# A change to a kernel

A Trainium2 kernel in raw Bass. Each change is traced through the code before it is run; then its result is given, and at the end why.

## The inputs

From the reference program:

~~~python
kernel_name = 'mk_rec_standalone_d1_rec_r8_82b683'
~~~

The reference program's inputs, by name, type and shape:

~~~text
r_x_num: float32 [512, 13]
r_x_cat: int32 [512, 26]
L0_rec_bias: float32 [1]
L0_rec_w_num: float32 [13, 1]
L0_rec_lin_cat: float32 [26, 12500, 1]
L0_rec_v_num: float32 [13, 64]
L0_rec_v_cat: float32 [26, 12500, 64]
L0_rec_W1: float32 [1677, 1024]
L0_rec_b1: float32 [1024]
L0_rec_W2: float32 [1024, 512]
L0_rec_b2: float32 [512]
L0_rec_W3: float32 [512, 256]
L0_rec_b3: float32 [256]
L0_rec_Wo: float32 [256, 1]
L0_rec_bo: float32 [1]
~~~

## The kernel

This version passes the check below.

~~~python
from contextlib import ExitStack
import concourse.bass as bass
from concourse import mybir
P = 128
F32 = mybir.dt.float32
F32R = mybir.dt.float32r
BF16 = mybir.dt.bfloat16
I32 = mybir.dt.int32
U8 = mybir.dt.uint8
ALU = mybir.AluOpType
ACT = mybir.ActivationFunctionType
AX = mybir.AxisListType
NUM = 13
FIELDS, VOCAB, K = 26, 12500, 64
ROW = K + 1
ROW_BYTES = 4 * ROW
BATCH = 512
TILES = BATCH // P
LAST = TILES - 1
H1, H2, H3 = 1024, 512, 256
CHUNKS = FIELDS * K // P
GROUPS = (CHUNKS + 1) // 2
HALF = 512
QUARTER = 256
STACK = 32
NV = K + 2
NW0, NV0, NX0 = 0, H1, H1 + NV
NSEL0 = NX0 + BATCH
NCOLS = NSEL0 + P
NROWS = 16
NPARTS = [slice(0, 544), slice(544, NX0), slice(NX0, NCOLS)]
W1_ITEMS, W2_ITEMS, W3_ITEMS = CHUNKS, (H1 // P) * H2 // H1, (H2 // P) * H3 // H1
ITEMS = W1_ITEMS + W2_ITEMS + W3_ITEMS
RING = 4
SHARED = W1_ITEMS + 1
SLOTS = 3
LATE_CHUNK = CHUNKS - 2
LATE = [(2, 2 * LATE_CHUNK + 1), (3, 2 * LATE_CHUNK + 1), (3, 2 * LATE_CHUNK)]
LATE_TILES = [2, 3]
SP_ROWS = 2 * P + STACK
ACT_BURST = 4
ACT_CHUNKS = CHUNKS + 4
LATE_FIELDS = [2 * LATE_CHUNK, 2 * LATE_CHUNK + 1]
def chunks_of(j):
    return 2 * j, min(2 * j + 2, CHUNKS)
def deepfm_kernel(nc, x_cat, late_cat, table, late_tables, numeric, row_consts, weights, out):
    with ExitStack() as ctx:
        def sb(name, shape, dt=F32):
            return ctx.enter_context(nc.sbuf_tensor(name, shape, dt))
        def ps(name, shape):
            return ctx.enter_context(nc.psum_tensor(name, shape, F32))
        def sem(name):
            return ctx.enter_context(nc.semaphore(name))
        cat = sb("cat", [P, TILES, FIELDS], I32)
        field_base = sb("field_base", [P, TILES, FIELDS], I32)
        rows = sb("rows", [P, TILES, FIELDS], I32)
        g = sb("g", [P, CHUNKS + len(LATE_TILES), 2 * ROW])
        late_cols = sb("late_cols", [1, len(LATE) * P], I32)
        ident = sb("ident", [P, P])
        ident_r = sb("ident_r", [P, P], F32R)
        w_hi = sb("w_hi", [P, ITEMS, H1], F32R)
        w_lo = sb("w_lo", [P, ITEMS, H1], F32R)
        raw = sb("raw", [P, RING, H1])
        out_rows = raw[0:LAST, 0, 0:P]
        out_last = raw[0:1, 0, P:2 * P]
        num_r = sb("num_r", [P, NCOLS], F32R)
        consts = sb("consts", [P, H3 + 2])
        v_sq = sb("v_sq", [STACK, 1])
        x_hi = sb("x_hi", [P, SLOTS, P], F32R)
        x_lo = sb("x_lo", [P, SLOTS, P], F32R)
        h1t_hi = sb("h1t_hi", [P, H1 // P, P], F32R)
        h1t_lo = sb("h1t_lo", [P, H1 // P, P], F32R)
        h2t_hi = sb("h2t_hi", [P, H2 // P, P], F32R)
        h2t_lo = sb("h2t_lo", [P, H2 // P, P], F32R)
        junk_sq = sb("junk_sq", [P, 2 * P], BF16)
        junk_h3 = sb("junk_h3", [P, H3], BF16)
        junk_fm = junk_h3[:, 0:K]
        field_sum = sb("field_sum", [P, 2, GROUPS, ROW])
        sq_sum = sb("sq_sum", [P, 2, GROUPS])
        num_terms = sb("num_terms", [P, TILES, NV + 2])
        lin_const = sb("lin_const", [P, 1])
        num_sq_half = sb("num_sq_half", [P, TILES])
        s_vec = sb("s_vec", [P, ROW])
        s_all = sb("s_all", [P, ROW])
        fm_a = sb("fm_a", [P, 1])
        fm_b = sb("fm_b", [P, 1])
        fm_c = sb("fm_c", [P, 1])
        fm = sb("fm", [P, TILES])
        deep = sb("deep", [P, TILES])
        totals = sb("totals", [P, LAST])
        hidden = sb("hidden", [P, NCOLS])
        h1 = hidden[:, 0:H1]
        h2 = hidden[:, H1:H1 + H2]
        x_sq = hidden[0:STACK, NX0:NX0 + BATCH]
        sums_flat = field_sum[:, :, :, :].rearrange("p t j v -> p (t j v)")
        late_wrap = sums_flat[0:1, 0:len(LATE) * P]
        wrap = sums_flat[:, GROUPS * ROW:GROUPS * ROW + TILES * FIELDS]
        acc1 = [ps(f"acc1_{i}", [P, HALF]) for i in range(2)]
        xt_ps = [ps(f"xt_ps{i}", [P, HALF]) for i in range(2)]
        ht_ps = [ps(f"ht_ps{i}", [P, HALF]) for i in range(2)]
        acc2 = ps("acc2", [P, HALF])
        acc3 = ps("acc3", [P, HALF])
        twin_ps = [ht_ps[0], ht_ps[1], acc2]
        act_twins = [ht_ps[1], acc2]
        quarter_ps = [ht_ps[0], ht_ps[1], xt_ps[1], acc1[0]]
        cat_in = [sem(f"cat_in{i}") for i in range(2)]
        late_cat_in = sem("late_cat_in")
        late_step = sem("late_step")
        late_ready = sem("late_ready")
        late_in = [sem(f"late_in{i}") for i in range(len(LATE))]
        late_pool_in = sem("late_pool_in")
        num_in = sem("num_in")
        consts_in = sem("consts_in")
        raw_in = [sem(f"raw_in{i}") for i in range(RING)]
        rows_in = [sem(f"rows_in{c}") for c in range(CHUNKS)]
        base_made = sem("base_made")
        zeros_made = sem("zeros_made")
        num_zeroed = sem("num_zeroed")
        ident_made = sem("ident_made")
        ident_r_made = sem("ident_r_made")
        index_step = sem("index_step")
        rows_ready = sem("rows_ready")
        hi_made = sem("hi_made")
        twin_made = sem("twin_made")
        act_twin_made = sem("act_twin_made")
        lo_made = sem("lo_made")
        num_hi_made = sem("num_hi_made")
        num_lo_made = sem("num_lo_made")
        squares_made = sem("squares_made")
        num_ps = sem("num_ps")
        num_step = sem("num_step")
        xt_done = sem("xt_done")
        xhi_act = sem("xhi_act")
        xhi_dve = sem("xhi_dve")
        xlo_done = sem("xlo_done")
        l1_done = sem("l1_done")
        l1_half0 = sem("l1_half0")
        squared = sem("squared")
        summed = sem("summed")
        relu1a = sem("relu1a")
        relu1b = sem("relu1b")
        h1t_done = sem("h1t_done")
        h1hi_done = sem("h1hi_done")
        h1lo_done = sem("h1lo_done")
        l2_done = sem("l2_done")
        relu2 = sem("relu2")
        relu2b = sem("relu2b")
        h2t_done = sem("h2t_done")
        h2hi_done = sem("h2hi_done")
        h2lo_done = sem("h2lo_done")
        l3_done = sem("l3_done")
        fm_step = sem("fm_step")
        fm_done = sem("fm_done")
        acc3_free = sem("acc3_free")
        deep_done = sem("deep_done")
        totals_made = sem("totals_made")
        row_turned = sem("row_turned")
        result_done = sem("result_done")
        stored = sem("stored")
        block = ctx.enter_context(nc.Block())
        def quarter(q):
            return slice(q * QUARTER, (q + 1) * QUARTER)
        def xt(n):
            return xt_ps[n % 2][:, 0:P]
        def xt_rows(n, count):
            return xt_ps[n % 2][0:count, P:2 * P]
        def is_late(t, c):
            return t in LATE_TILES and c == LATE_CHUNK
        def slot_of(t, c):
            return CHUNKS + LATE_TILES.index(t) if is_late(t, c) else c
        def slots_of(t, j):
            c0, c1 = chunks_of(j)
            return slice(c0, slot_of(t, c1 - 1) + 1, max(1, slot_of(t, c1 - 1) - c0))
        def embeddings(t, j):
            return g[:, slots_of(t, j), 1:1 + 2 * K]
        def linear(t, j):
            return g[:, slots_of(t, j), 0:2 * ROW:2 * ROW - 1]
        def high_by_act(t, c):
            return n_of(t, c) < ACT_CHUNKS or (t == LAST and c >= CHUNKS - 2)
        def n_of(t, c):
            return t * CHUNKS + c
        def x_high_made(eng, t, c):
            n = n_of(t, c)
            if n < ACT_CHUNKS:
                eng.wait_ge(xhi_act, n + 1)
            elif high_by_act(t, c):
                eng.wait_ge(xhi_act, ACT_CHUNKS + c - (CHUNKS - 2) + 1)
            else:
                eng.wait_ge(xhi_dve, n - ACT_CHUNKS + 1)
        def chunk_landed(eng, t, c):
            if is_late(t, c):
                for i, (tile, _) in enumerate(LATE):
                    if tile == t:
                        eng.wait_ge(late_in[i], 16 * P)
                if t == 2:
                    eng.wait_ge(late_pool_in, 16)
            else:
                eng.wait_ge(rows_in[c], 32 * (t + 1))
        def late_numbers(eng, n0, count):
            numbers = [eng.alloc_register(f"late{n}") for n in range(n0, n0 + count)]
            eng.load(numbers, late_cols[0:1, n0:n0 + count])
            return numbers
        def late_row(eng, n, number):
            i, p = n // P, n % P
            tile, field = LATE[i]
            a = field % 2
            where = bass.ds(eng.snap(number, donate=True), ROW_BYTES)
            to = g[p:p + 1, CHUNKS + LATE_TILES.index(tile), a * ROW:(a + 1) * ROW]
            eng.dma_start(to.bitcast(U8), late_bytes[field][:, where]).then_inc(late_in[i], 16)
            eng.free_register(number)
        late_bytes = {f: late_tables[f].rearrange("v k -> (v k)").bitcast(U8).rearrange("(a b) -> a b", a=1)
                      for f in LATE_FIELDS}
        @block.sync
        def _(sp):
            by_tile = x_cat.rearrange("(t p) f -> p t f", p=P)
            sp.dma_start(cat[:, 0, :], x_cat[0:P, :]).then_inc(cat_in[0], 16)
            sp.dma_start(late_cols[:, :], late_cat).then_inc(late_cat_in, 16)
            sp.dma_start(raw[:, 0, :], weights[0]).then_inc(raw_in[0], 16)
            sp.dma_start(raw[:, 1, :], weights[1]).then_inc(raw_in[1], 16)
            sp.dma_start(raw[:, 2, :], weights[2]).then_inc(raw_in[2], 16)
            sp.dma_start(cat[:, 1:TILES, :], by_tile[:, 1:TILES, :]).then_inc(cat_in[1], 16)
            sp.dma_start(raw[:, 3, :], weights[3]).then_inc(raw_in[3], 16)
            sp.wait_ge(late_ready, 1)
            for n0 in range(0, SP_ROWS, STACK):
                for k, number in enumerate(late_numbers(sp, n0, STACK)):
                    late_row(sp, n0 + k, number)
            by_rows = out.rearrange("(t b) o -> t (b o)", b=P)
            sp.wait_ge(result_done, 1)
            sp.dma_start(by_rows[0:LAST, :], out_rows).then_inc(stored, 16)
            sp.wait_ge(result_done, 2)
            sp.dma_start(by_rows[LAST:TILES, :], out_last).then_inc(stored, 16)
            sp.wait_ge(stored, 32)
        @block.gpsimd
        def _(pool):
            pool.iota(field_base[:, :, :], [[0, TILES], [VOCAB, FIELDS]], base=0,
                      channel_multiplier=0).then_inc(base_made, 1)
            pool.memset(ident[:, :], 0.0).then_inc(zeros_made, 1)
            pool.wait_ge(zeros_made, 1)
            pool.affine_select(out=ident[:, :], in_=ident[:, :], compare_op=ALU.not_equal, fill=1.0,
                               base=0, pattern=[[-1, P]], channel_multiplier=1).then_inc(ident_made, 1)
            for t in range(TILES):
                if t < 2:
                    pool.wait_ge(rows_ready, t + 1)
                for c in range(CHUNKS):
                    late = is_late(t, c)
                    if t > 0 and not late:
                        pool.wait_ge(xt_done, (t - 1) * CHUNKS + c + 1)
                        if c % 2 == 0:
                            pool.wait_ge(squared, (t - 1) * GROUPS + c // 2 + 1)
                            pool.wait_ge(summed, 2 * ((t - 1) * GROUPS + c // 2 + 1))
                    for a in range(2):
                        if late and (t, 2 * c + a) in LATE:
                            continue
                        pool.indirect_dma_start(
                            g[:, slot_of(t, c), a * ROW:(a + 1) * ROW], None, table,
                            bass.IndirectOffsetOnAxis(rows[:, t, 2 * c + a:2 * c + a + 1], 0))\
                            .then_inc(late_pool_in if late else rows_in[c], 16)
        @block.scalar
        def _(act):
            def weight(i):
                act.wait_ge(lo_made, 2 * (i - RING + 1))
                act.dma_start(raw[:, i % RING, :], weights[i]).then_inc(raw_in[i % RING], 16)
            def numeric_stacks(k0, k1):
                for k in range(k0, k1):
                    n = NSEL0 if k == 1 else NCOLS
                    act.dma_start(hidden[k * STACK:k * STACK + NROWS, 0:n], numeric[:, 0:n])\
                      .then_inc(num_in, 16)
            def high_part(i):
                act.wait_ge(raw_in[i % RING], 16 * (i // RING + 1))
                act.activation(w_hi[:, i, :], raw[:, i % RING, :], ACT.Copy).then_inc(hi_made, 1)
                if i >= SHARED:
                    act.wait_ge(lo_made, 2 * i - 2)
                    act.activation(act_twins[i % 2][:, :].bitcast(F32R), raw[:, i % RING, HALF:H1], ACT.Copy)\
                       .then_inc(act_twin_made, 1)
            def x_high(t, c):
                n = t * CHUNKS + c
                if n >= SLOTS:
                    act.wait_ge(l1_done, n - SLOTS + 1)
                act.wait_ge(xt_done, n + 1)
                act.activation(x_hi[:, n % SLOTS, :], xt(n), ACT.Copy).then_inc(xhi_act, 1)
            def squares(t, j):
                c0, c1 = chunks_of(j)
                for c in range(c0, c1):
                    chunk_landed(act, t, c)
                if j == 0 and t >= 2:
                    act.wait_ge(fm_done, t - 1)
                if t * GROUPS + j > 0:
                    act.wait_ge(squared, t * GROUPS + j)
                act.activation(junk_sq[:, 0:(c1 - c0) * P], embeddings(t, j), ACT.Square,
                               accum_out=sq_sum[:, t % 2, j:j + 1]).then_inc(squared, 1)
            def numeric_high(part):
                act.wait_ge(num_in, 48)
                act.activation(num_r[:, NPARTS[part]], hidden[:, NPARTS[part]], ACT.Copy)\
                   .then_inc(num_hi_made, 1)
            def numeric_squares():
                act.activation(junk_h3[0:STACK, 0:K], hidden[0:STACK, NV0:NV0 + K], ACT.Square,
                               accum_out=v_sq[:, :]).then_inc(squares_made, 1)
                act.wait_ge(num_hi_made, len(NPARTS))
                act.activation(x_sq, x_sq, ACT.Square).then_inc(squares_made, 1)
            def hidden1_relu(t):
                act.wait_ge(l1_half0, t + 1)
                act.activation(h1[:, 0:HALF], acc1[0][:, :], ACT.Relu).then_inc(relu1a, 1)
            def hidden1_high(t, a):
                act.wait_ge(h1t_done, 2 * t + a + 1)
                act.activation(h1t_hi[:, 4 * a:4 * a + 4, :], ht_ps[a][:, :], ACT.Copy)\
                   .then_inc(h1hi_done, 1)
            def hidden2_relu(t):
                act.wait_ge(l2_done, t + 1)
                act.activation(h2, acc2[:, :], ACT.Relu).then_inc(relu2, 1)
            def hidden2_high(t):
                act.wait_ge(h2t_done, t + 1)
                act.activation(h2t_hi[:, :, :], ht_ps[0][:, :], ACT.Copy).then_inc(h2hi_done, 1)
            act.wait_ge(ident_made, 1)
            act.activation(ident_r[:, :], ident[:, :], ACT.Copy).then_inc(ident_r_made, 1)
            high_part(0)
            high_part(1)
            for c in range(CHUNKS):
                x_high(0, c)
                weight(c + RING)
                if c + 2 <= W1_ITEMS + 1:
                    high_part(c + 2)
                if c == 1:
                    act.wait_ge(num_zeroed, 1)
                    numeric_stacks(0, 1)
                if c == 2:
                    numeric_stacks(1, 3)
                if c == 4:
                    act.dma_start(consts[:, :], row_consts).then_inc(consts_in, 16)
                if c % 2 or c == CHUNKS - 1:
                    squares(0, c // 2)
                if 5 <= c <= 7:
                    numeric_high(c - 5)
                if c == 8:
                    numeric_squares()
            late = iter(range(SP_ROWS, len(LATE) * P, ACT_BURST))
            def rows_by_act():
                n0 = next(late)
                for k, number in enumerate(late_numbers(act, n0, ACT_BURST)):
                    late_row(act, n0 + k, number)
            hidden1_relu(0)
            x_high(1, 0)
            weight(17)
            high_part(15)
            x_high(1, 1)
            squares(1, 0)
            high_part(16)
            x_high(1, 2)
            high_part(17)
            x_high(1, 3)
            squares(1, 1)
            hidden1_high(0, 0)
            hidden1_high(0, 1)
            squares(1, 2)
            hidden2_relu(0)
            squares(1, 3)
            hidden2_high(0)
            for j in range(4, GROUPS):
                rows_by_act()
                squares(1, j)
                rows_by_act()
            for t in range(2, TILES):
                hidden1_relu(t - 1)
                hidden1_high(t - 1, 0)
                hidden1_high(t - 1, 1)
                rows_by_act()
                squares(t, 0)
                hidden2_relu(t - 1)
                hidden2_high(t - 1)
                for j in range(1, GROUPS - 2):
                    rows_by_act()
                    squares(t, j)
                    rows_by_act()
                for c in (CHUNKS - 2, CHUNKS - 1):
                    if t == LAST:
                        x_high(t, c)
                    squares(t, c // 2)
            act.wait_ge(l1_half0, TILES)
            for q in range(2):
                act.activation(h1[:, quarter(q)], acc1[0][:, quarter(q)], ACT.Relu).then_inc(relu1a, 1)
            for q in range(4):
                act.wait_ge(h1t_done, 2 * LAST + q + 1)
                act.activation(h1t_hi[:, 2 * q:2 * q + 2, :], quarter_ps[q][:, 0:QUARTER], ACT.Copy)\
                   .then_inc(h1hi_done, 1)
            act.wait_ge(l2_done, TILES)
            act.activation(hidden[:, H1:H1 + QUARTER], acc2[:, 0:QUARTER], ACT.Relu).then_inc(relu2, 1)
            for a in range(2):
                act.wait_ge(h2t_done, TILES + a)
                act.activation(h2t_hi[:, 2 * a:2 * a + 2, :], ht_ps[a][:, 0:2 * P], ACT.Copy)\
                   .then_inc(h2hi_done, 1)
        @block.vector
        def _(dve):
            flat = cat[:, :, :].rearrange("p t f -> p (t f)")
            all_rows = rows[:, :, :].rearrange("p t f -> p (t f)")
            base = field_base[:, :, :].rearrange("p t f -> p (t f)")
            def row_numbers(cols, step):
                dve.tensor_scalar(wrap[:, cols], flat[:, cols], 0.0, float(VOCAB), ALU.is_lt, ALU.mult)\
                   .then_inc(index_step, 1)
                dve.wait_ge(index_step, step + 1)
                dve.scalar_tensor_tensor(wrap[:, cols], flat[:, cols], -float(VOCAB), wrap[:, cols],
                                         ALU.max, ALU.add).then_inc(index_step, 1)
                dve.wait_ge(index_step, step + 2)
                dve.wait_ge(base_made, 1)
                dve.scalar_tensor_tensor(all_rows[:, cols], wrap[:, cols], float(VOCAB - 1), base[:, cols],
                                         ALU.min, ALU.add).then_inc(rows_ready, 1)
            def late_row_numbers():
                dve.wait_ge(late_cat_in, 16)
                dve.tensor_scalar(late_wrap, late_cols[:, :], 0.0, float(VOCAB), ALU.is_lt, ALU.mult)\
                   .then_inc(late_step, 1)
                dve.wait_ge(late_step, 1)
                dve.scalar_tensor_tensor(late_wrap, late_cols[:, :], -float(VOCAB), late_wrap,
                                         ALU.max, ALU.add).then_inc(late_step, 1)
                dve.wait_ge(late_step, 2)
                dve.tensor_scalar(late_cols[:, :], late_wrap, float(VOCAB - 1), float(ROW_BYTES),
                                  ALU.min, ALU.mult).then_inc(late_ready, 1)
            def low_part(d):
                i, cols = d // 2, slice(d % 2 * HALF, (d % 2 + 1) * HALF)
                if i < SHARED:
                    dve.wait_ge(twin_made, d + 1)
                    twin = twin_ps[d % 3]
                elif d % 2 == 0:
                    dve.wait_ge(twin_made, 2 * SHARED + i - SHARED + 1)
                    twin = ht_ps[0]
                else:
                    dve.wait_ge(act_twin_made, i - SHARED + 1)
                    twin = act_twins[i % 2]
                dve.tensor_tensor(w_lo[:, i, cols], raw[:, i % RING, cols], twin[:, :],
                                  ALU.subtract).then_inc(lo_made, 1)
            def numeric_low(part, rows_, cols):
                dve.wait_ge(num_hi_made, part + 1)
                tile = num_r[rows_, cols]
                dve.tensor_tensor(tile, hidden[rows_, cols], tile.bitcast(F32), ALU.subtract)\
                   .then_inc(num_lo_made, 1)
            def numeric_terms():
                dve.wait_ge(num_ps, TILES)
                terms = acc3[:, 0:TILES * (NV + 2)].rearrange("p (t v) -> p t v", t=TILES)
                dve.tensor_copy(num_terms[:, :, 0:NV + 1], terms[:, :, 0:NV + 1])\
                   .then_inc(acc3_free, 1)
                dve.wait_ge(consts_in, 16)
                dve.tensor_tensor(lin_const[:, :], consts[:, H3:H3 + 1], consts[:, H3 + 1:H3 + 2],
                                  ALU.add).then_inc(num_step, 1)
                dve.wait_ge(acc3_free, 1)
                dve.wait_ge(num_step, 1)
                dve.tensor_scalar(num_sq_half[:, :], num_terms[:, :, NV], -0.5, lin_const[:, :],
                                  ALU.mult, ALU.add).then_inc(num_step, 1)
                dve.wait_ge(num_step, 2)
                dve.tensor_tensor(num_terms[:, :, K], num_terms[:, :, K], num_sq_half[:, :],
                                  ALU.add).then_inc(num_step, 1)
            def x_low(t, c):
                n = t * CHUNKS + c
                if not high_by_act(t, c):
                    dve.wait_ge(l1_done, n - SLOTS + 1)
                    dve.wait_ge(xt_done, n + 1)
                    dve.tensor_copy(x_hi[:, n % SLOTS, :], xt(n)).then_inc(xhi_dve, 1)
                x_high_made(dve, t, c)
                dve.tensor_tensor(x_lo[:, n % SLOTS, :], xt(n), x_hi[:, n % SLOTS, :].bitcast(F32),
                                  ALU.subtract).then_inc(xlo_done, 1)
            def sums(t, j):
                for c in range(*chunks_of(j)):
                    chunk_landed(dve, t, c)
                dve.tensor_reduce(field_sum[:, t % 2, j, 0:K],
                                  embeddings(t, j).rearrange("p c (a k) -> p k c a", a=2),
                                  AX.XY, ALU.add).then_inc(summed, 1)
                dve.tensor_reduce(field_sum[:, t % 2, j, K:ROW], linear(t, j), AX.XY, ALU.add)\
                   .then_inc(summed, 1)
            def hidden1_relu(t):
                dve.wait_ge(l1_done, (t + 1) * CHUNKS)
                dve.tensor_scalar(h1[:, HALF:H1], acc1[1][:, :], 0.0, None, ALU.max).then_inc(relu1b, 1)
            def hidden1_low(t, a):
                dve.wait_ge(h1hi_done, 2 * t + a + 1)
                dve.tensor_tensor(h1t_lo[:, 4 * a:4 * a + 4, :],
                                  ht_ps[a][:, :].rearrange("p (c b) -> p c b", b=P),
                                  h1t_hi[:, 4 * a:4 * a + 4, :].bitcast(F32), ALU.subtract)\
                   .then_inc(h1lo_done, 1)
            def hidden2_low(t):
                dve.wait_ge(h2hi_done, t + 1)
                dve.tensor_tensor(h2t_lo[:, :, :], ht_ps[0][:, :].rearrange("p (c b) -> p c b", b=P),
                                  h2t_hi[:, :, :].bitcast(F32), ALU.subtract).then_inc(h2lo_done, 1)
            def field_sums(t):
                dve.wait_ge(summed, 2 * (t + 1) * GROUPS)
                dve.tensor_reduce(s_vec[:, :], field_sum[:, t % 2, :, :].rearrange("p j k -> p k j"), AX.X,
                                  ALU.add).then_inc(fm_step, 1)
            def all_sums(t):
                dve.wait_ge(fm_step, 5 * t + 1)
                dve.tensor_tensor(s_all[:, :], s_vec[:, :], num_terms[:, t, 0:ROW], ALU.add)\
                   .then_inc(fm_step, 1)
                dve.wait_ge(squared, (t + 1) * GROUPS)
                dve.tensor_reduce(fm_b[:, :], sq_sum[:, t % 2, :], AX.X, ALU.add).then_inc(fm_step, 1)
            def interactions(t):
                dve.wait_ge(fm_step, 5 * t + 3)
                dve.tensor_tensor_reduce(junk_fm, s_all[:, 0:K], s_all[:, 0:K], 0.5, 0.0,
                                         ALU.mult, ALU.add, fm_a[:, :]).then_inc(fm_step, 1)
                dve.scalar_tensor_tensor(fm_c[:, :], fm_b[:, :], -0.5, s_all[:, K:ROW],
                                         ALU.mult, ALU.add).then_inc(fm_step, 1)
                dve.wait_ge(fm_step, 5 * t + 5)
                dve.tensor_tensor(fm[:, t:t + 1], fm_c[:, :], fm_a[:, :], ALU.add).then_inc(fm_done, 1)
            def deep_sum(t):
                dve.wait_ge(l3_done, t + 1)
                dve.scalar_tensor_tensor(junk_h3[:, :], acc3[:, 0:H3], 0.0, consts[:, 0:H3],
                                         ALU.max, ALU.mult, accum_out=deep[:, t:t + 1])\
                   .then_inc(deep_done, 1)
            def first_totals():
                dve.wait_ge(fm_done, LAST)
                dve.wait_ge(deep_done, LAST)
                dve.tensor_tensor(totals[:, :], fm[:, 0:LAST], deep[:, 0:LAST], ALU.add)\
                   .then_inc(totals_made, 1)
            def first_rows(n):
                dve.wait_ge(row_turned, 1)
                dve.tensor_copy(out_rows, xt_rows(n, LAST)).then_inc(result_done, 1)
            def last_row(n):
                dve.wait_ge(row_turned, 2)
                dve.tensor_copy(out_last, xt_rows(n, 1)).then_inc(result_done, 1)
            dve.wait_ge(cat_in[0], 16)
            row_numbers(slice(0, FIELDS), 0)
            late_row_numbers()
            dve.memset(hidden[:, :], 0.0).then_inc(num_zeroed, 1)
            low_part(0)
            low_part(1)
            for c in range(CHUNKS):
                x_low(0, c)
                if c == 2:
                    dve.wait_ge(cat_in[1], 16)
                    row_numbers(slice(FIELDS, TILES * FIELDS), 2)
                low_part(2 * c + 2)
                low_part(2 * c + 3)
                if c % 2 or c == CHUNKS - 1:
                    sums(0, c // 2)
                if c == 6 or c == 7:
                    numeric_low(c - 6, slice(2 * STACK, 3 * STACK), NPARTS[c - 6])
                if c == 8:
                    numeric_low(2, slice(STACK, 2 * STACK), slice(NX0, NSEL0))
            hidden1_relu(0)
            x_low(1, 0)
            low_part(28)
            low_part(29)
            x_low(1, 1)
            low_part(30)
            low_part(31)
            x_low(1, 2)
            low_part(32)
            low_part(33)
            x_low(1, 3)
            low_part(34)
            low_part(35)
            sums(1, 0)
            sums(1, 1)
            x_low(1, 4)
            hidden1_low(0, 0)
            hidden1_low(0, 1)
            x_low(1, 5)
            numeric_terms()
            sums(1, 2)
            x_low(1, 6)
            x_low(1, 7)
            sums(1, 3)
            hidden2_low(0)
            x_low(1, 8)
            field_sums(0)
            x_low(1, 9)
            sums(1, 4)
            x_low(1, 10)
            dve.wait_ge(num_step, 3)
            all_sums(0)
            deep_sum(0)
            x_low(1, 11)
            interactions(0)
            sums(1, 5)
            x_low(1, 12)
            sums(1, 6)
            for t in range(2, TILES):
                hidden1_relu(t - 1)
                x_low(t, 0)
                hidden1_low(t - 1, 0)
                hidden1_low(t - 1, 1)
                x_low(t, 1)
                field_sums(t - 1)
                x_low(t, 2)
                sums(t, 0)
                x_low(t, 3)
                all_sums(t - 1)
                hidden2_low(t - 1)
                x_low(t, 4)
                interactions(t - 1)
                sums(t, 1)
                x_low(t, 5)
                sums(t, 2)
                x_low(t, 6)
                deep_sum(t - 1)
                if t == LAST:
                    first_totals()
                x_low(t, 7)
                sums(t, 3)
                x_low(t, 8)
                if t == LAST:
                    first_rows(t * CHUNKS + 7)
                for c in range(9, CHUNKS):
                    x_low(t, c)
                    if c % 2 or c == CHUNKS - 1:
                        sums(t, c // 2)
            dve.wait_ge(l1_done, TILES * CHUNKS)
            for q in range(2, 4):
                dve.tensor_scalar(h1[:, quarter(q)], acc1[1][:, quarter(q - 2)], 0.0, None, ALU.max)\
                   .then_inc(relu1b, 1)
            for q in range(4):
                dve.wait_ge(h1hi_done, 2 * LAST + q + 1)
                dve.tensor_tensor(h1t_lo[:, 2 * q:2 * q + 2, :],
                                  quarter_ps[q][:, 0:QUARTER].rearrange("p (c b) -> p c b", b=P),
                                  h1t_hi[:, 2 * q:2 * q + 2, :].bitcast(F32), ALU.subtract)\
                   .then_inc(h1lo_done, 1)
            field_sums(LAST)
            all_sums(LAST)
            interactions(LAST)
            dve.wait_ge(l2_done, TILES + 1)
            dve.tensor_scalar(hidden[:, H1 + QUARTER:H1 + H2], xt_ps[0][:, 0:QUARTER], 0.0, None, ALU.max)\
               .then_inc(relu2b, 1)
            for a in range(2):
                dve.wait_ge(h2hi_done, TILES + a)
                dve.tensor_tensor(h2t_lo[:, 2 * a:2 * a + 2, :],
                                  ht_ps[a][:, 0:2 * P].rearrange("p (c b) -> p c b", b=P),
                                  h2t_hi[:, 2 * a:2 * a + 2, :].bitcast(F32), ALU.subtract)\
                   .then_inc(h2lo_done, 1)
            deep_sum(LAST)
            last_row(1)
        @block.tensor
        def _(pe):
            halves = [(acc1[a], slice(a * HALF, (a + 1) * HALF)) for a in range(2)]
            pick = num_r[:, NSEL0:NCOLS]
            def twin(i):
                pe.wait_ge(hi_made, i + 1)
                if i >= SHARED:
                    pe.wait_ge(lo_made, 2 * i if i == SHARED else 2 * i - 1)
                    pe.matmul(ht_ps[0][:, :], ident_r[:, :], w_hi[:, i, 0:HALF], start=True, stop=True)\
                        .then_inc(twin_made, 1)
                    return
                for a in range(2):
                    d = 2 * i + a
                    if d >= 3:
                        pe.wait_ge(lo_made, d - 2)
                    pe.matmul(twin_ps[d % 3][:, :], ident_r[:, :], w_hi[:, i, a * HALF:(a + 1) * HALF],
                              start=True, stop=True).then_inc(twin_made, 1)
            def turn_rows(t, c):
                n = t * CHUNKS + c
                if n >= 2:
                    pe.wait_ge(xlo_done, n - 1)
                chunk_landed(pe, t, c)
                pe.transpose(xt(n), g[:, slot_of(t, c), 1:1 + P], ident[:, :]).then_inc(xt_done, 1)
            def first_step(t):
                n = t * CHUNKS
                x_high_made(pe, t, 0)
                for a, relu in enumerate((relu1a, relu1b)):
                    acc, w = halves[a]
                    pe.wait_ge(relu, t)
                    pe.matmul(acc[:, :], x_hi[:, n % SLOTS, :], w_hi[:, 0, w], start=True, stop=False)
                    pe.matmul(acc[:, :], x_hi[:, n % SLOTS, :], w_lo[:, 0, w], start=False, stop=False)
                    if a == 0:
                        turn_rows(t, 1)
                pe.wait_ge(xlo_done, n + 1)
                for acc, w in halves:
                    mm = pe.matmul(acc[:, :], x_lo[:, n % SLOTS, :], w_hi[:, 0, w], start=False, stop=False)
                mm.then_inc(l1_done, 1)
            def layer1_a(t, c):
                n = t * CHUNKS + c
                x_high_made(pe, t, c)
                for acc, w in halves:
                    pe.matmul(acc[:, :], x_hi[:, n % SLOTS, :], w_hi[:, c, w], start=(c == 0), stop=False)
            def layer1_b(t, c):
                n = t * CHUNKS + c
                if t == 0:
                    pe.wait_ge(lo_made, 2 * (c + 1))
                for acc, w in halves:
                    pe.matmul(acc[:, :], x_hi[:, n % SLOTS, :], w_lo[:, c, w], start=False, stop=False)
                pe.wait_ge(xlo_done, n + 1)
                for acc, w in halves:
                    mm = pe.matmul(acc[:, :], x_lo[:, n % SLOTS, :], w_hi[:, c, w], start=False, stop=False)
                mm.then_inc(l1_done, 1)
            def layer1_last(t):
                c = CHUNKS - 1
                n = t * CHUNKS + c
                if t == 0:
                    pe.wait_ge(lo_made, 2 * (c + 1))
                x_high_made(pe, t, c)
                for a, (acc, w) in enumerate(halves):
                    pe.matmul(acc[:, :], x_hi[:, n % SLOTS, :], w_hi[:, c, w], start=False, stop=False)
                    pe.matmul(acc[:, :], x_hi[:, n % SLOTS, :], w_lo[:, c, w], start=False, stop=False)
                    if a == 0:
                        pe.wait_ge(xlo_done, n + 1)
                    pe.matmul(acc[:, :], x_lo[:, n % SLOTS, :], w_hi[:, c, w], start=False, stop=True)\
                        .then_inc(l1_half0 if a == 0 else l1_done, 1)
            def layer1_numeric(t):
                for acc, w in halves:
                    pe.matmul(acc[:, :], num_r[:, NX0 + t * P:NX0 + (t + 1) * P], num_r[:, w],
                              start=False, stop=False)
            def step(t, c):
                layer1_a(t, c)
                turn_rows(t, c + 1)
                layer1_b(t, c)
            def numeric_terms(t):
                at = t * (NV + 2)
                pe.matmul(acc3[:, at:at + NV], num_r[:, NX0 + t * P:NX0 + (t + 1) * P],
                          num_r[:, NV0:NV0 + NV], start=True, stop=True)
                pe.matmul(acc3[:, at + NV:at + NV + 1], x_sq[:, t * P:(t + 1) * P], v_sq[:, :],
                          start=True, stop=True).then_inc(num_ps, 1)
            def turn_hidden1(t):
                for a, relu in enumerate((relu1a, relu1b)):
                    if a == 1:
                        if t > 0:
                            pe.wait_ge(relu2, t)
                        pe.matmul(acc2[:, :], pick, num_r[:, 0:H2], start=True, stop=False)
                    pe.wait_ge(relu, t + 1)
                    if t == 0:
                        pe.wait_ge(lo_made, 2 * ITEMS)
                    elif a == 0:
                        pe.wait_ge(h2lo_done, t)
                    else:
                        pe.wait_ge(h1lo_done, 2 * t)
                    for c in range(4):
                        mm = pe.transpose(ht_ps[a][:, c * P:(c + 1) * P],
                                          h1[:, a * HALF + c * P:a * HALF + (c + 1) * P], ident[:, :])
                    mm.then_inc(h1t_done, 1)
            def layer2(t, half):
                chunks = [(c, W1_ITEMS + c // 2, slice(c % 2 * H2, (c % 2 + 1) * H2))
                          for c in range(4 * half, 4 * half + 4)]
                pe.wait_ge(h1hi_done, 2 * t + half + 1)
                for c, i, w in chunks:
                    pe.matmul(acc2[:, :], h1t_hi[:, c, :], w_hi[:, i, w], start=False, stop=False)
                    pe.matmul(acc2[:, :], h1t_hi[:, c, :], w_lo[:, i, w], start=False, stop=False)
                pe.wait_ge(h1lo_done, 2 * t + half + 1)
                for c, i, w in chunks:
                    mm = pe.matmul(acc2[:, :], h1t_lo[:, c, :], w_hi[:, i, w], start=False,
                                   stop=(c == H1 // P - 1))
                if half == 1:
                    mm.then_inc(l2_done, 1)
            def turn_hidden2(t):
                pe.wait_ge(relu2, t + 1)
                pe.wait_ge(h1lo_done, 2 * t + 1)
                for c in range(4):
                    mm = pe.transpose(ht_ps[0][:, c * P:(c + 1) * P], h2[:, c * P:(c + 1) * P],
                                      ident[:, :])
                mm.then_inc(h2t_done, 1)
            i3 = W1_ITEMS + W2_ITEMS
            def layer3_high(chunks):
                for c in chunks:
                    w = slice(c * H3, (c + 1) * H3)
                    pe.matmul(acc3[:, 0:H3], h2t_hi[:, c, :], w_hi[:, i3, w], start=False, stop=False)
                    pe.matmul(acc3[:, 0:H3], h2t_hi[:, c, :], w_lo[:, i3, w], start=False, stop=False)
            def layer3_low(chunks, last):
                for c in chunks:
                    mm = pe.matmul(acc3[:, 0:H3], h2t_lo[:, c, :], w_hi[:, i3, c * H3:(c + 1) * H3],
                                   start=False, stop=(last and c == H2 // P - 1))
                return mm
            def layer3_bias(t):
                if t == 0:
                    pe.wait_ge(acc3_free, 1)
                else:
                    pe.wait_ge(deep_done, t)
                pe.matmul(acc3[:, 0:H3], pick, num_r[:, H2:H2 + H3], start=True, stop=False)
            def layer3(t):
                layer3_bias(t)
                pe.wait_ge(h2hi_done, t + 1)
                layer3_high(range(4))
                pe.wait_ge(h2lo_done, t + 1)
                layer3_low(range(4), True).then_inc(l3_done, 1)
            def first_rows(n):
                pe.wait_ge(totals_made, 1)
                pe.matmul(xt_rows(n, LAST), totals[:, :], ident[:, :], start=True, stop=True)\
                    .then_inc(row_turned, 1)
            def last_row(n):
                pe.wait_ge(fm_done, TILES)
                pe.matmul(xt_rows(n, 1), fm[:, LAST:TILES], ident[:, :], start=True, stop=False)
                pe.wait_ge(deep_done, TILES)
                pe.matmul(xt_rows(n, 1), deep[:, LAST:TILES], ident[:, :], start=False, stop=True)\
                    .then_inc(row_turned, 1)
            pe.wait_ge(ident_r_made, 1)
            twin(0)
            turn_rows(0, 0)
            for c in range(CHUNKS - 1):
                twin(c + 1)
                step(0, c)
                if c == 9:
                    pe.wait_ge(num_lo_made, 3)
                    pe.wait_ge(squares_made, 2)
                if c >= 9:
                    numeric_terms(c - 9)
                if c == 10:
                    layer1_numeric(0)
            twin(CHUNKS)
            layer1_last(0)
            turn_rows(1, 0)
            twin(14)
            first_step(1)
            numeric_terms(3)
            twin(15)
            step(1, 1)
            twin(16)
            step(1, 2)
            twin(17)
            step(1, 3)
            turn_hidden1(0)
            step(1, 4)
            layer2(0, 0)
            step(1, 5)
            layer2(0, 1)
            step(1, 6)
            turn_hidden2(0)
            step(1, 7)
            layer3(0)
            step(1, 8)
            layer1_numeric(1)
            for c in range(9, CHUNKS - 1):
                step(1, c)
            layer1_last(1)
            parts = [(acc2[:, 0:QUARTER], 0), (xt_ps[0][:, 0:QUARTER], QUARTER)]
            for t in range(2, TILES):
                turn_rows(t, 0)
                turn_hidden1(t - 1)
                first_step(t)
                layer2(t - 1, 0)
                step(t, 1)
                layer2(t - 1, 1)
                step(t, 2)
                turn_hidden2(t - 1)
                step(t, 3)
                layer3(t - 1)
                step(t, 4)
                layer1_numeric(t)
                step(t, 5)
                step(t, 6)
                if t == LAST:
                    layer1_a(t, 7)
                    turn_rows(t, 8)
                    pe.wait_ge(xlo_done, t * CHUNKS + 8)
                    first_rows(t * CHUNKS + 7)
                    layer1_b(t, 7)
                    pe.wait_ge(result_done, 1)
                else:
                    step(t, 7)
                for c in range(8, CHUNKS - 1):
                    if t < LAST or c < CHUNKS - 2:
                        step(t, c)
                if t == LAST:
                    layer1_a(t, CHUNKS - 2)
                    layer1_b(t, CHUNKS - 2)
                    turn_rows(t, CHUNKS - 1)
                    pe.wait_ge(relu2, LAST)
                    for acc, at in parts:
                        pe.matmul(acc, pick, num_r[:, at:at + QUARTER], start=True, stop=False)
                layer1_last(t)
            def part2(c, at):
                i, w0 = W1_ITEMS + c // 2, c % 2 * H2 + at
                return i, slice(w0, w0 + QUARTER)
            def part2_high(chunks, acc, at):
                for c in chunks:
                    i, w = part2(c, at)
                    pe.matmul(acc, h1t_hi[:, c, :], w_hi[:, i, w], start=False, stop=False)
                    pe.matmul(acc, h1t_hi[:, c, :], w_lo[:, i, w], start=False, stop=False)
            def part2_low(chunks, acc, at):
                for c in chunks:
                    i, w = part2(c, at)
                    mm = pe.matmul(acc, h1t_lo[:, c, :], w_hi[:, i, w], start=False,
                                   stop=(c == H1 // P - 1))
                return mm
            def turn_quarter(q):
                for c in range(2):
                    mm = pe.transpose(quarter_ps[q][:, c * P:(c + 1) * P],
                                      h1[:, (2 * q + c) * P:(2 * q + c + 1) * P], ident[:, :])
                mm.then_inc(h1t_done, 1)
            pe.wait_ge(h2lo_done, LAST)
            pe.wait_ge(relu1a, TILES)
            turn_quarter(0)
            pe.wait_ge(relu1a, TILES + 1)
            turn_quarter(1)
            pe.wait_ge(relu1b, TILES)
            turn_quarter(2)
            pe.wait_ge(h1hi_done, 2 * LAST + 1)
            for acc, at in parts:
                part2_high(range(0, 2), acc, at)
            pe.wait_ge(relu1b, TILES + 1)
            turn_quarter(3)
            pe.wait_ge(h1hi_done, 2 * LAST + 2)
            for acc, at in parts:
                part2_high(range(2, 4), acc, at)
            pe.wait_ge(h1lo_done, 2 * LAST + 2)
            for acc, at in parts:
                part2_low(range(0, 4), acc, at)
            pe.wait_ge(h1hi_done, 2 * LAST + 4)
            part2_high(range(4, 8), *parts[0])
            pe.wait_ge(h1lo_done, 2 * LAST + 4)
            part2_low(range(4, 8), *parts[0]).then_inc(l2_done, 1)
            part2_high(range(4, 8), *parts[1])
            pe.wait_ge(relu2, TILES)
            for c in range(2):
                mm = pe.transpose(ht_ps[0][:, c * P:(c + 1) * P], h2[:, c * P:(c + 1) * P], ident[:, :])
            mm.then_inc(h2t_done, 1)
            part2_low(range(4, 8), *parts[1]).then_inc(l2_done, 1)
            layer3_bias(LAST)
            pe.wait_ge(h2hi_done, TILES)
            layer3_high(range(0, 2))
            pe.wait_ge(relu2b, 1)
            for c in range(2):
                mm = pe.transpose(ht_ps[1][:, c * P:(c + 1) * P], h2[:, (2 + c) * P:(3 + c) * P], ident[:, :])
            mm.then_inc(h2t_done, 1)
            pe.wait_ge(h2lo_done, TILES)
            layer3_low(range(0, 2), False)
            pe.wait_ge(h2hi_done, TILES + 1)
            layer3_high(range(2, 4))
            pe.wait_ge(h2lo_done, TILES + 1)
            layer3_low(range(2, 4), True).then_inc(l3_done, 1)
            last_row(1)
def kernel(r_x_num, r_x_cat, L0_rec_bias, L0_rec_w_num, L0_rec_lin_cat, L0_rec_v_num, L0_rec_v_cat,
           L0_rec_W1, L0_rec_b1, L0_rec_W2, L0_rec_b2, L0_rec_W3, L0_rec_b3, L0_rec_Wo, L0_rec_bo):
    import numpy as np
    import concourse.bacc as bacc
    from concourse.bass_utils import run_bass_kernel_spmd
    f32 = np.float32
    x_num, x_cat = np.asarray(r_x_num), np.ascontiguousarray(r_x_cat)
    W1, W2, W3 = np.asarray(L0_rec_W1), np.asarray(L0_rec_W2), np.asarray(L0_rec_W3)
    v_cat, lin_cat = np.asarray(L0_rec_v_cat), np.asarray(L0_rec_lin_cat)
    table = np.empty((FIELDS, VOCAB, ROW), f32)
    table[0::2, :, 1:], table[0::2, :, :1] = v_cat[0::2], lin_cat[0::2]
    table[1::2, :, :K], table[1::2, :, K:] = v_cat[1::2], lin_cat[1::2]
    table = table.reshape(FIELDS * VOCAB, ROW)
    numeric = np.zeros((NROWS, NCOLS), f32)
    numeric[:NUM, :H1] = W1[:NUM]
    numeric[NUM, :H1] = np.asarray(L0_rec_b1)
    numeric[NUM + 1, :H2] = np.asarray(L0_rec_b2)
    numeric[NUM + 1, H2:H2 + H3] = np.asarray(L0_rec_b3)
    numeric[:NUM, NV0:NV0 + K] = np.asarray(L0_rec_v_num)
    numeric[:NUM, NV0 + K:NV0 + K + 1] = np.asarray(L0_rec_w_num)
    numeric[:NUM, NX0:NSEL0] = x_num.T
    numeric[NUM, NX0:NSEL0] = 1.0
    numeric[NUM + 1, NSEL0:] = 1.0
    row_consts = np.empty((P, H3 + 2), f32)
    row_consts[:, :H3] = np.asarray(L0_rec_Wo)[:, 0]
    row_consts[:, H3] = np.asarray(L0_rec_bias)
    row_consts[:, H3 + 1] = np.asarray(L0_rec_bo)
    weights = np.concatenate([
        W1[NUM:].reshape(W1_ITEMS, P, H1),
        W2.reshape(W2_ITEMS, 2, P, H2).transpose(0, 2, 1, 3).reshape(W2_ITEMS, P, H1),
        W3.reshape(W3_ITEMS, 4, P, H3).transpose(0, 2, 1, 3).reshape(W3_ITEMS, P, H1)])
    late_cat = np.concatenate([x_cat[t * P:(t + 1) * P, f] for t, f in LATE]).reshape(1, len(LATE) * P)
    by_field = table.reshape(FIELDS, VOCAB, ROW)
    arrays = {"x_cat": x_cat, "late_cat": late_cat, "table": table, "numeric": numeric, "row_consts": row_consts,
              "weights": weights, **{f"late_table{f}": by_field[f] for f in LATE_FIELDS}}
    nc = bacc.Bacc("TRN2", target_bir_lowering=False, num_devices=1)
    args = {name: nc.dram_tensor(f"in_{name}", a.shape, mybir.dt.from_np(a.dtype), kind="ExternalInput").ap()
            for name, a in arrays.items()}
    out = nc.dram_tensor("out", (BATCH, 1), F32, kind="ExternalOutput").ap()
    late_tables = {f: args[f"late_table{f}"] for f in LATE_FIELDS}
    deepfm_kernel(nc, args["x_cat"], args["late_cat"], args["table"], late_tables, args["numeric"],
                  args["row_consts"], args["weights"], out)
    r = run_bass_kernel_spmd(nc, [{f"in_{name}": a for name, a in arrays.items()}], core_ids=[0])
    return r.results[0]["out"]
~~~

## The check

Each version is built for the chip and then run in the instruction-level simulator with its race detector on. The run must end, and the outputs must be finite and agree with the reference within bounds. A version can fail by a data race, a semaphore race, a deadlock, NaN or inf, wrong values, a read of memory that it has not written, or a refusal by the build. The simulator fills memory that was never written with NaN and refuses most reads of bytes that still belong to an earlier tile. The race detector takes semaphore waits and drains, with what follows from them, as order. Queue order serves between TensorE's matmuls and transposes, except in the row-tile case below; on another engine it does not order a compute instruction's write after an earlier compute instruction's read, whatever the distance. It also counts as data races, when nothing orders them, two engines on one PSUM bank and 32-partition quadrant, reads included; two matmuls from different row tiles of one tiling mode into one bank and quadrant; and two Pool instructions in which different Q7 cores both read or both write the same 16 partitions, the cores being counted from each operand's start partition. A wait on an engine's compute instruction covers its earlier compute instructions. Most reads of SBUF or PSUM bytes last written under another tensor's name are refused, padding included.

## Change 1, to the kernel above

~~~diff
--- before.py
+++ after.py
@@ -39,7 +39,7 @@
 LATE_TILES = [2, 3]
 SP_ROWS = 2 * P + STACK
 ACT_BURST = 4
-ACT_CHUNKS = CHUNKS + 4
+ACT_CHUNK0 = CHUNKS + 5
 LATE_FIELDS = [2 * LATE_CHUNK, 2 * LATE_CHUNK + 1]
 def chunks_of(j):
     return 2 * j, min(2 * j + 2, CHUNKS)
@@ -130,8 +130,7 @@
         num_ps = sem("num_ps")
         num_step = sem("num_step")
         xt_done = sem("xt_done")
-        xhi_act = sem("xhi_act")
-        xhi_dve = sem("xhi_dve")
+        xhi_done = sem("xhi_done")
         xlo_done = sem("xlo_done")
         l1_done = sem("l1_done")
         l1_half0 = sem("l1_half0")
@@ -175,18 +174,6 @@
             return g[:, slots_of(t, j), 1:1 + 2 * K]
         def linear(t, j):
             return g[:, slots_of(t, j), 0:2 * ROW:2 * ROW - 1]
-        def high_by_act(t, c):
-            return n_of(t, c) < ACT_CHUNKS or (t == LAST and c >= CHUNKS - 2)
-        def n_of(t, c):
-            return t * CHUNKS + c
-        def x_high_made(eng, t, c):
-            n = n_of(t, c)
-            if n < ACT_CHUNKS:
-                eng.wait_ge(xhi_act, n + 1)
-            elif high_by_act(t, c):
-                eng.wait_ge(xhi_act, ACT_CHUNKS + c - (CHUNKS - 2) + 1)
-            else:
-                eng.wait_ge(xhi_dve, n - ACT_CHUNKS + 1)
         def chunk_landed(eng, t, c):
             if is_late(t, c):
                 for i, (tile, _) in enumerate(LATE):
@@ -277,7 +264,7 @@
                 if n >= SLOTS:
                     act.wait_ge(l1_done, n - SLOTS + 1)
                 act.wait_ge(xt_done, n + 1)
-                act.activation(x_hi[:, n % SLOTS, :], xt(n), ACT.Copy).then_inc(xhi_act, 1)
+                act.activation(x_hi[:, n % SLOTS, :], xt(n), ACT.Copy).then_inc(xhi_done, 1)
             def squares(t, j):
                 c0, c1 = chunks_of(j)
                 for c in range(c0, c1):
@@ -337,6 +324,12 @@
                 n0 = next(late)
                 for k, number in enumerate(late_numbers(act, n0, ACT_BURST)):
                     late_row(act, n0 + k, number)
+            def chunk(t, c):
+                x_high(t, c)
+                if t * CHUNKS + c >= ACT_CHUNK0 and (t == 1 or c >= 4) and (t < LAST or c < LATE_CHUNK):
+                    rows_by_act()
+                if c % 2 or c == CHUNKS - 1:
+                    squares(t, c // 2)
             hidden1_relu(0)
             x_high(1, 0)
             weight(17)
@@ -346,34 +339,29 @@
             high_part(16)
             x_high(1, 2)
             high_part(17)
-            x_high(1, 3)
-            squares(1, 1)
+            chunk(1, 3)
+            chunk(1, 4)
             hidden1_high(0, 0)
             hidden1_high(0, 1)
-            squares(1, 2)
+            chunk(1, 5)
+            chunk(1, 6)
             hidden2_relu(0)
-            squares(1, 3)
+            chunk(1, 7)
             hidden2_high(0)
-            for j in range(4, GROUPS):
-                rows_by_act()
-                squares(1, j)
-                rows_by_act()
+            for c in range(8, CHUNKS):
+                chunk(1, c)
             for t in range(2, TILES):
                 hidden1_relu(t - 1)
+                chunk(t, 0)
                 hidden1_high(t - 1, 0)
                 hidden1_high(t - 1, 1)
-                rows_by_act()
-                squares(t, 0)
+                chunk(t, 1)
+                chunk(t, 2)
                 hidden2_relu(t - 1)
+                chunk(t, 3)
                 hidden2_high(t - 1)
-                for j in range(1, GROUPS - 2):
-                    rows_by_act()
-                    squares(t, j)
-                    rows_by_act()
-                for c in (CHUNKS - 2, CHUNKS - 1):
-                    if t == LAST:
-                        x_high(t, c)
-                    squares(t, c // 2)
+                for c in range(4, CHUNKS):
+                    chunk(t, c)
             act.wait_ge(l1_half0, TILES)
             for q in range(2):
                 act.activation(h1[:, quarter(q)], acc1[0][:, quarter(q)], ACT.Relu).then_inc(relu1a, 1)
@@ -447,11 +435,7 @@
                                   ALU.add).then_inc(num_step, 1)
             def x_low(t, c):
                 n = t * CHUNKS + c
-                if not high_by_act(t, c):
-                    dve.wait_ge(l1_done, n - SLOTS + 1)
-                    dve.wait_ge(xt_done, n + 1)
-                    dve.tensor_copy(x_hi[:, n % SLOTS, :], xt(n)).then_inc(xhi_dve, 1)
-                x_high_made(dve, t, c)
+                dve.wait_ge(xhi_done, n + 1)
                 dve.tensor_tensor(x_lo[:, n % SLOTS, :], xt(n), x_hi[:, n % SLOTS, :].bitcast(F32),
                                   ALU.subtract).then_inc(xlo_done, 1)
             def sums(t, j):
@@ -560,9 +544,9 @@
             x_low(1, 10)
             dve.wait_ge(num_step, 3)
             all_sums(0)
-            deep_sum(0)
             x_low(1, 11)
             interactions(0)
+            deep_sum(0)
             sums(1, 5)
             x_low(1, 12)
             sums(1, 6)
@@ -645,7 +629,7 @@
                 pe.transpose(xt(n), g[:, slot_of(t, c), 1:1 + P], ident[:, :]).then_inc(xt_done, 1)
             def first_step(t):
                 n = t * CHUNKS
-                x_high_made(pe, t, 0)
+                pe.wait_ge(xhi_done, n + 1)
                 for a, relu in enumerate((relu1a, relu1b)):
                     acc, w = halves[a]
                     pe.wait_ge(relu, t)
@@ -659,7 +643,7 @@
                 mm.then_inc(l1_done, 1)
             def layer1_a(t, c):
                 n = t * CHUNKS + c
-                x_high_made(pe, t, c)
+                pe.wait_ge(xhi_done, n + 1)
                 for acc, w in halves:
                     pe.matmul(acc[:, :], x_hi[:, n % SLOTS, :], w_hi[:, c, w], start=(c == 0), stop=False)
             def layer1_b(t, c):
@@ -677,7 +661,7 @@
                 n = t * CHUNKS + c
                 if t == 0:
                     pe.wait_ge(lo_made, 2 * (c + 1))
-                x_high_made(pe, t, c)
+                pe.wait_ge(xhi_done, n + 1)
                 for a, (acc, w) in enumerate(halves):
                     pe.matmul(acc[:, :], x_hi[:, n % SLOTS, :], w_hi[:, c, w], start=False, stop=False)
                     pe.matmul(acc[:, :], x_hi[:, n % SLOTS, :], w_lo[:, c, w], start=False, stop=False)
~~~

### Trace

1. Hunks in order.
   - `ACT_CHUNKS` becomes `ACT_CHUNK0 = CHUNKS + 5 = 18`.
   - Semaphores `xhi_act` and `xhi_dve` become `xhi_done`; `high_by_act`, `n_of` and `x_high_made` go.
   - `x_high` increments `xhi_done`.
   - A new `chunk(t, c)` on ScalarE does `x_high`, perhaps a row burst, perhaps `squares`; the ScalarE order for tiles 1 to 3 is rebuilt around it.
   - `x_low` loses its VectorE copy, with the waits on `l1_done`, `xt_done` and its own `xhi_dve`.
   - `deep_sum(0)` moves behind `interactions(0)`; both write `junk_h3`.
   - Three PE waits become `xhi_done >= n + 1`.

2. Names. The removed helpers were called in `x_low`, `first_step`, `layer1_a`, `layer1_last` and the old ScalarE loop; every one of these is rewritten. `chunk` stands after `rows_by_act` in the same function. Only ScalarE increments `xhi_done`, once per chunk in chunk order: 13 in tile 0, three direct calls for (1,0) to (1,2), then `chunk` for 16 to 51. Value n+1 therefore means chunk n, up to 52, with no mixture of increments.

3. Does the burst iterator run dry or leave rows unissued? `range(288, 384, 4)` has 24 items. Tile 1 with n >= 18 gives c = 5..12, 8 bursts. Tile 2 gives c = 4..12, 9 bursts. Tile 3 gives c = 4..10, 7 bursts. The sum is 24. The last burst follows `x_high(3, 10)`, ahead of `x_high(3, 11)`, whose transpose needs `late_in[2] >= 2048`. PE requests that transpose in `step(3, 10)`, and nothing the burst needs depends on it.

4. The first burst now comes earlier, at (1,5). Are the `late_cols` numbers ordered before ScalarE loads them? VectorE writes them in `late_row_numbers()` before any `low_part`, and `weight(i)` waits for `lo_made`. A wait on an engine's compute instruction covers its earlier compute instructions. Slot 14 of `g` has no earlier user.

5. Slot and bank reuse with ScalarE making every high part. At n = 30, `x_high` writes slot 0 after `l1_done >= 28`, meaning chunk 27 is done; PE had waited `xlo_done >= 28` for it. Both the PE readers and the VectorE reader of slot 0 are covered, and `x_lo` follows through `xhi_done`. For the bank, `turn_rows` at n waits `xlo_done >= n - 1`, so `x_low(n-2)` has read it, and that had waited for `x_high(n-2)`. ScalarE and VectorE never meet on one `xt_ps` bank: `x_low(n)` waits for `xhi_done >= n + 1`.

6. Other uses of `xt_ps`. `first_rows` writes `xt_ps[0]` at n = 46 after `xlo_done >= 47`, and PE waits `result_done >= 1` before turning n = 48. ScalarE may be reading chunk 47 then, which is bank 1. `parts` writes `xt_ps[0]` after `layer1_b(3, 11)` waited `xlo_done >= 51`, past its last reader n = 50. These close.

7. Deadlock, tile 1. `x_high(1,4)` needs `l1_done >= 15` and `xt_done >= 18`; PE turns chunk 17 inside `step(1,3)`, before `turn_hidden1(0)`. Then `hidden1_high` 0 and 1 follow that turn. `x_high(1,5)` needs `step(1,4)`'s turn, with `xhi_done >= 18` already given. `x_high(1,6)` needs `layer2(0,0)`, thus `hidden1_low(0,0)`, which VectorE runs after `x_low(1,4)`: available. `hidden2_relu(0)` needs `layer2(0,1)`, behind `step(1,5)` and `x_low(1,5)`. `x_high(1,7)` needs `step(1,6)`, whose `xhi_done >= 20` came from (1,6). `hidden2_high(0)` then follows `turn_hidden2(0)`, for which `relu2` is set. `x_high(1,8)` is turned in `step(1,7)`, before `layer3(0)`. No cycle.

8. Tile 2. `turn_rows(2,0)` precedes `turn_hidden1(1)`, so `chunk(2,0)` may stand before `hidden1_high`. `chunk(2,1)` needs the turn in `first_step(2)`, which waits `xhi_done >= 27` and `relu1a >= 2`, both past. Its `squares(2,0)` waits `fm_done >= 1` from `interactions(0)`, behind `x_low(1,11)`. `chunk(2,2)` needs `step(2,1)`, after `layer2(1,0)` and `hidden1_low(1,0)`. `hidden2_relu(1)` follows `layer2(1,1)`; `chunk(2,3)` needs `step(2,2)`; `hidden2_high(1)` needs `turn_hidden2(1)`, behind `x_low(2,2)`. `deep_sum(1)` needs `layer3(1)`, before `step(2,4)`. Pool's refills wait on earlier `squares` and `sums` only.

9. Tile 3's end: PE at (3,7) waits `totals_made`, which VectorE gives before `x_low(3,7)`; `result_done` needs `x_low(3,8)`, whose chunk 47 was turned before the wait. `x_high(3,12)` follows `turn_rows(3,12)`. This ends too.

10. The removed self-wait on `xhi_dve` is the dangerous loss: it ordered earlier VectorE work before later VectorE work. The Trainium skill's Vector engine page says the pipeline flush is no data fence on that engine. Which pairs leaned on it? First, `junk_h3`: in the old order `deep_sum(0)` wrote it, then `interactions(0)` wrote `junk_fm`, with only `x_low(1, 11)`'s self-wait between, since `fm_step >= 3` predates `deep_sum(0)`. In the new order `interactions(0)` ends with a wait for `fm_step >= 5`, which covers the `tensor_tensor_reduce`, and `deep_sum(0)` comes after. Closed by the move itself.

11. Later `junk_h3` pairs. From `deep_sum(0)` to `interactions(1)`: `field_sums(1)` waits `summed >= 28`, incremented by `sums(1, 6)`, later than `deep_sum(0)` in the queue. From `interactions(1)` to `deep_sum(1)`: `fm_step >= 10`. For `deep_sum(1)` and `deep_sum(2)`, the next `field_sums` wait does it. At the end `fm_step >= 20` precedes `deep_sum(LAST)`.

12. The small VectorE buffers. `field_sum[0]` rewritten by `sums(2,0)` after `field_sums(0)` read it: `all_sums(0)` waits `fm_step >= 1`. `field_sum[1]` in tile 3: `all_sums(1)` waits `fm_step >= 6`. `s_vec` is rewritten after `fm_step >= 5t+3` and `5t+5`. `s_all` and `fm_b` are read by two instructions that the `5t+5` wait covers. `fm_c` and `fm_a` are read by the last `tensor_tensor`; the next `field_sums` waits on `summed` from a later `sums`, before the next `interactions`. `num_terms` keeps `dve.wait_ge(num_step, 3)`. `first_totals` waits on `fm_done` and `deep_done`.

13. `acc3`: `deep_sum(0)` reads it later, but `layer3_bias(1)` waits `deep_done >= 1`. Values: the ScalarE Copy into F32R is the one tile 0 already used, and the low part subtracts what was actually stored. Operands are legal for ScalarE: PSUM in, SBUF out.

14. Weighing: no fault was found on any place traced. The riskiest new access is the `junk_h3` write of the moved `deep_sum(0)`, now without a self-wait in `x_low`; `dve.wait_ge(fm_step, 5 * t + 5)` closes it. The forecast is a pass, with the remaining doubt on some same-engine pair that leaned on `xhi_dve` unseen.

Verdict before the run: it passes the check (chance of passing: 89 in 100).

### Result

The version passed the check. It also gave the right result on a Trainium2 chip.

## Why change 1 passed

A near version failed with a data race:

~~~text
RaceCondition: Single-core race (core 0)
WRITE(junk_h3) without proper synchronization with prior op WRITE(junk_h3) which is DVE instruction #109, but this WRITE is only synchronized with DVE instructions through #108.
Prior Instruction I-1496 : DVE TensorScalarPtr wait:S[l3_done]>=1 out=[dt.bfloat16@junk_h3_set:[[256, 128], [1, 256]], dt.float32@deep_set:[[4, 128], [1, 1]]] in=[dt.float32@acc3_set:[[512, 128], [1, 256]], 0, dt.float32@consts_set:[[258, 128], [1, 256]]] op0=AluOpType.max reverse0=False op1=AluOpType.mult reverse1=False apply_transpose=False is_tensor_scalar_addr=False is_scalar_tensor_tensor=True is_tensor_tensor_scan=False negate_second_output=False  update:S[deep_done]++1
[cut]
~~~

From that version to this one:

~~~diff
--- before.py
+++ after.py
@@ -545,7 +545,7 @@
             dve.wait_ge(num_step, 3)
             all_sums(0)
-            deep_sum(0)
             x_low(1, 11)
             interactions(0)
+            deep_sum(0)
             sums(1, 5)
             x_low(1, 12)
~~~

The risk in this change is the loss of the VectorE self-wait in `x_low`. Both `deep_sum` and `interactions` write `junk_h3` (through `junk_fm`). In the passing kernel `deep_sum(0)` came first; `x_low(1, 11)`, with n = 24, then copied on VectorE and waited for `xhi_dve` >= 8, and that wait covered the earlier `deep_sum(0)`. Now `x_low` waits only for `xhi_done`, which ScalarE increments.

The near version kept `deep_sum(0)` ahead of `interactions(0)`. Its message names two writes of `junk_h3`, the prior one with `wait:S[l3_done]>=1` and `S[deep_done]++1`, which is `deep_sum(0)`, instruction #109. The later write is likely the `tensor_tensor_reduce` of `interactions(0)`. Its `fm_step` >= 3 is met by the last instruction of `all_sums(0)`, fitting "only synchronized with DVE instructions through #108".

With `deep_sum(0)` moved behind `interactions(0)`, `dve.wait_ge(fm_step, 5 * t + 5)` covers the reduce first. The next write, in `interactions(1)`, comes after `field_sums(1)` waits for `summed` >= 28, which `sums(1, 6)` completes behind `deep_sum(0)`.

The rule, from the check and the message, is that VectorE queue order does not order these writes; a wait does. The Trainium skill's Vector engine page likewise says its drain is no data-visibility fence. The near version was not run on a chip.

The trace in hindsight. The forecast was right. Steps 10 and 11 decided it: the lost self-wait, the `junk_h3` pair and the waits that now close it. Step 2 is false in "and the old ScalarE loop": that loop called `x_high` under `if t == LAST:` and none of the removed helpers, which were called in `x_low`, the three PE functions and among themselves. Step 8 is false in "Pool's refills wait on earlier `squares` and `sums` only": they also wait for `xt_done` >= (t - 1) * CHUNKS + c + 1, the earlier tile's transpose, and tiles 0 and 1 for `rows_ready`. Neither changes the deadlock finding. The doubt in step 14 about another pair leaning on `xhi_dve` is settled for the simulator's race detector by the pass.

To carry over. When a change removes a VectorE instruction together with the engine's wait on it, list each pair of VectorE writes to a shared scratch buffer on either side and find the wait that still covers the earlier one.
